# A change to a kernel

A Trainium2 kernel in raw Bass. Each change is traced through the code before it is run; then its result is given, and at the end why.

## The inputs

The reference program's inputs, by name, type and shape:

~~~text
x: float32 [3125, 256]
src: int32 [53125]
dst: int32 [53125]
edge_weight: float32 [53125]
L0_gnn_W0: float32 [128, 256]
L0_gnn_b0: float32 [128]
L0_gnn_W1: float32 [128, 128]
L0_gnn_b1: float32 [128]
L0_mix_wq: float32 [256, 256]
L0_mix_wk: float32 [256, 256]
L0_mix_wv: float32 [256, 256]
L0_mix_wo: float32 [256, 256]
L0_mix_bo: float32 [256]
L0_mix_ln_k_g: float32 [64]
L0_mix_ln_k_b: float32 [64]
L0_mix_ln_v_g: float32 [64]
L0_mix_ln_v_b: float32 [64]
L0_ffn_gate_w: float32 [256, 8]
L0_ffn_gate_b: float32 [8]
L0_ffn_w1: float32 [8, 256, 1024]
L0_ffn_b1: float32 [8, 1024]
L0_ffn_w2: float32 [8, 1024, 256]
L0_ffn_b2: float32 [8, 256]
~~~

## The kernel

This version passes the check below. Parts that the changes do not touch are left out, as marked.

~~~python
from contextlib import ExitStack, contextmanager
import concourse.bass as bass
from concourse import mybir
from concourse.alu_op_type import AluOpType as ALU
F32 = mybir.dt.float32
BF16 = mybir.dt.bfloat16
F16 = mybir.dt.float16
I32 = mybir.dt.int32
ACT = mybir.ActivationFunctionType
AX_X = mybir.AxisListType.X
ds = bass.ds
N = 3125
E = 53125
D = 256
H = 128
P = 128
NT = 25
NE = 8
CAPX = 489
XS = 512
RES = 256 + 2
ROW = 256 + RES
NOWHERE = 1 << 20
F = 1024
NH = 8
HD = 64
FMAX = 3.4028234663852886e38
LAST = N - (NT - 1) * P
NP = NT * P
NR = NT + 1
EXTRA = NT
NG = NT * NR
EP = 125
ET = E // EP
WC = 18
C2 = WC // 2
WIN = P * WC
SW = NR * WC
GROUPS = ((0, 2), (2, 6), (6, 16), (16, 25))
KT = 5
OWN = 1024.0
MAGIC = float(1.5 * 2 ** 23)
CHUNK = 391
EPS = 1e-5
NWL = 11
XG = ((0, 7), (7, 13), (13, 19), (19, 25))
LG = ((0, 7), (7, 25))
STRIPS = [list(range(4 * k, 4 * k + 4)) for k in range(5)] + [[20, 21, 22], [23, 24]]
NS = len(STRIPS)
UNITS = [[(j, s) for s in STRIPS[k]] for k in range(NS - 1) for j in range(NT)]
UNITS += [[(j, s) for j in range(i, min(i + 2, NT)) for s in STRIPS[-1]] for i in range(0, NT, 2)]
NU = len(UNITS)
ENDW = P + LAST
ENDN = 14
NC = 32
LEAD = NT
ROOT_SEED = float(0x5F3759DF)
Z1 = STRIPS[:NS - 2] + [[20, 21], [22], [23, 24]]
NZ = len(Z1)
GATES = Z1[:NZ - 2] + [[22, 23, 24]]
NGT = len(GATES)
DOTS, DOT_TILES = 4, 2
WARM = 11
SPLIT = 25
Z_ENDS = [[min(5 * k + 5, NC) for k in range(NS)], [NC + 5 * k + 5 for k in range(NZ - 3)] + [NC + SPLIT + 1, NC + SPLIT + 6, NC + SPLIT + 8]]
def gate_of(k):
    return min(k, NGT - 1)
def freed(g):
    return g + 1 if g < NC + SPLIT else g + 2
def strip_of(u):
    return min(u // NT, NS - 1)
def width(tiles):
    return sum(P if t < NT - 1 else LAST for t in tiles)
def strip_with(t):
    return min(t // 4, NS - 2) if t < STRIPS[-1][0] else NS - 1
def chunk_of(u):
    return u // 5 if u < NT * (NS - 1) else NC - 2 + (u - NT * (NS - 1)) // (ENDN // 2)
def first_unit(n):
    return 5 * n if n < NC - 2 else NT * (NS - 1) + (n - NC + 2) * (ENDN // 2)
def last_unit(n):
    return first_unit(n + 1) - 1 if n < NC - 1 else NU - 1
def place_of(u):
    return u % 5 * 512 if u < NT * (NS - 1) else (u - first_unit(chunk_of(u))) * 2 * ENDW
def chunk_width(n):
    return 5 * 512 if n < NC - 2 else ENDW * (ENDN if n == NC - 2 else NT - ENDN)
def strip_end(k):
    return NT * (k + 1) - 1 if k < NS - 1 else NU - 1
KV_LAG = 5
HOT_IT, BUILD_IT, APPLY_IT = 2, 3, 4
HN_AT = {}
# ... lines 91 to 93 left out
MIX_AT = {40 + 4 * _m: _m for _m in range(NT - 3)}
KV_AT, T1_AT, M_AT, FOUND_AT = 33, 37, 39, 60
def ge(eng, semaphore, value):
    if not isinstance(value, int) or value > 0:
        eng.wait_ge(semaphore, value)
def graph_program(nc, a, out):
    ctx = ExitStack()
    with ctx:
        def sb(name, shape, dt=F32):
            return ctx.enter_context(nc.sbuf_tensor(name, shape, dt))
        def sem(name):
            return ctx.enter_context(nc.semaphore(name))
        def dram(name, shape, dt=F32):
            return nc.dram_tensor(name, shape, dt, kind="Internal").ap()
# ... lines 108 to 110 left out
        XX = sb("XX", [P, NT, ROW])
        XN, X1 = XX[:, :, 0:D], XX[:, :, D:2 * D]
        kp, ids = XX[:, :, 2 * D], XX[:, :, 2 * D + 1].bitcast(I32)
        XT = sb("XT", [P, 2, NP])
        HB = sb("HB", [P, NT, D])
        RY = sb("RY", [P, 6450])
        RING = sb("RING", [P, 5, 2560])
        W = sb("W", [P, 4096])
# ... lines 119 to 138 left out
        Y = RY[:, 3250:6450].rearrange("p (t n) -> p t n", n=H)
        ohk = [RY[:, 3250 + 1152 * i:4402 + 1152 * i].bitcast(BF16) for i in range(2)]
        V = W[:, 0:2340].bitcast(BF16).rearrange("p (b n) -> p b n", b=2)
# ... lines 142 to 167 left out
        KC = [ring[:, 5120 + 512 * i:5632 + 512 * i] for i in range(5)] + [RY[:, 5554:6066]]
# ... lines 169 to 198 left out
        tile_no = sb("tile_no", [P, NT])
        ones_f = sb("ones_f", [P, P])
        ident = sb("ident", [P, P])
        ident_b = sb("ident_b", [P, P], BF16)
        own_b = sb("own_b", [P, P], BF16)
        before = sb("before", [P, P], BF16)
# ... lines 205 to 223 left out
        M = W[:, 3364:3876].rearrange("p (c n) -> p c n", c=2)
# ... lines 225 to 229 left out
        OHS = gate[:, 100:204].bitcast(BF16).rearrange("p (t e) -> p t e", e=NE)
# ... lines 231 to 248 left out
        ps = ctx.enter_context(nc.psum_tensor("ps", [P, 8, 512], F32))
        BUILD = (0, 1)
        ACC = 3
        KVACC = 2
        RANK = 5
        MISC = 6
        PROD = 7
        HNB = 5
        MIXB = 6
        TURN = (2, 7)
        mix_bank = lambda m: MIXB if m < NT - 2 else ACC + m - (NT - 2)
        XTB = 3
        LGB = 5
        CNB = 6
# ... lines 263 to 276 left out
        s_tot0 = sem("s_tot0")
        s_base = sem("s_base")
        s_win = [sem(f"s_win{g}") for g in range(len(GROUPS))]
        s_dve = sem("s_dve")
# ... lines 281 to 386 left out
        def more_rounds(eng):
            count = eng.value_load(rounds[0:1, 0:1], min_val=1, max_val=2)
            with eng.If(count > 1):
                with eng.Fori(1, count) as k:
                    yield k
        block = ctx.enter_context(nc.Block())
        @block.sync
        def _(sp):
# ... lines 395 to 399 left out
            def window(g, j):
                first = sp.value_load(base_i[0:1, ds(j, 1)], min_val=0, max_val=E - WIN)
                for to, name in ((src_w, "src"), (dst_w, "dst"), (val_w, "edge_weight")):
                    sp.dma_start(to[:, ds(j * WC, WC)], a[name][ds(first, WIN)].rearrange("(p c) -> p c", c=WC)).then_inc(s_win[g], 16)
# ... lines 404 to 434 left out
            with more_rounds(sp):
# ... lines 436 to 445 left out
                def put(c, jj, last):
                    j = c * 5 + jj
                    sp.wait_ge(m_add, j + 2)
                    sp.dma_start(wide[:, ds(c, 1), :, jj * 512:(jj + 1) * 512].rearrange("k a p n -> (a p) k n"),
                                 e_tile[:, 0:6 * 512].rearrange("p (k n) -> p k n", k=6)).then_inc(m_store, 16)
                    if last:
                        to = adj_dram[30 + j // ENDN, :, j % ENDN * ENDW:(j % ENDN + 1) * ENDW]
                    else:
                        to = adj_dram[30][:, ds(c * 5 * ENDW + jj * ENDW, ENDW)]
                    sp.dma_start(to, e_tile[:, STRIPS[-1][0] * P:STRIPS[-1][0] * P + ENDW]).then_inc(m_store, 16)
                    sp.wait_ge(m_store, j * 32 + 32)
                    sp.sem_inc(m_kept, 1)
# ... lines 458 to 460 left out
                for c in range(2, 5):
                    for jj in range(5):
                        put(c, jj, True)
                with sp.Fori(0, 6) as k:
                    for c in range(5):
# ... lines 466 to 473 left out
            def weights(e, s):
                for q in range(4):
                    sp.dma_start(w1s[s][32 * q:32 * q + 32, :, :], a["L0_ffn_w1"][ds(e, 1), q * HD:(q + 1) * HD, :].rearrange("a (c i) f -> i (a c) f", i=32)).then_inc(s_wl[s], 16)
                sp.dma_start(w2s[s], a["L0_ffn_w2"][ds(e, 1), :, :].rearrange("a (c p) f -> p (a c) f", p=P)).then_inc(s_wl[s], 16)
            def tokens(e, s, quarters=(0, 1, 2, 3)):
                blocks = xbuf_dram[ds(e * XS, XS), :].rearrange("(b j) (q f) -> q j b f", j=32, q=4)
                for q in quarters:
                    sp.dma_start(xbs[32 * q:32 * q + 32, s, :, :], blocks[q]).then_inc(s_tok[s], 16)
            def kept_rows(e, s):
                sp.dma_start(rbs[:, s, :, :], rbuf_dram[ds(e * XS, XS), :].rearrange("(c p) f -> p c f", p=P)).then_inc(s_res[s], 16)
            def before(t0, t1):
                last = min(t1, NT - 1)
                sp.dma_start(out[t0 * P:last * P, :].rearrange("(t p) d -> p t d", p=P), X1[:, t0:last, :]).then_inc(s_pre, 16)
                if t1 == NT:
                    sp.dma_start(out[last * P:N, :], X1[0:LAST, last, :]).then_inc(s_pre, 16)
# ... lines 489 to 531 left out
        def _(gp):
            gp.iota(ints[:, 0:NT], pattern=[[P, NT]], base=0, channel_multiplier=0).then_inc(s_const, 1)
            gp.memset(ones_f[:, :], 1.0).then_inc(s_const, 1)
            gp.memset(X1[:, NT - 1, :], 0.0).then_inc(s_zero, 1)
            gp.iota(ids, pattern=[[P, NT]], base=0, channel_multiplier=1).then_inc(s_zero, 1)
# ... lines 537 to 540 left out
            gp.wait_ge(s_const, 2)
            gp.affine_select(out=before_f, in_=ones_f[:, :], compare_op=ALU.is_gt, fill=0.0,
                             base=0, pattern=[[1, P]], channel_multiplier=-1).then_inc(s_const, 1)
            gp.affine_select(out=ident[:, :], in_=ones_f[:, :], compare_op=ALU.is_equal, fill=0.0,
                             base=0, pattern=[[1, P]], channel_multiplier=-1).then_inc(s_const, 1)
            gp.affine_select(out=upto[:, :], in_=ones_f[:, :], compare_op=ALU.is_ge, fill=0.0,
                             base=0, pattern=[[1, P]], channel_multiplier=-1).then_inc(s_const, 1)
            gp.wait_ge(s_const, 9)
# ... lines 549 to 588 left out
            def scatter(k):
                gp.wait_ge(s_slot, k + 1)
                gp.wait_ge(s_xn2, k + 1)
                for j in GATES[k]:
                    gp.indirect_dma_start(xbuf_dram[:, :], bass.IndirectOffsetOnAxis(ap=sidx[:, j:j + 1], axis=0),
                                          XX[:, j, 0:D], None, bounds_check=NE * XS - 1, oob_is_err=False).then_inc(s_disp, 16)
            def scatter_rest(k):
                gp.wait_ge(s_prob, k + 1)
                for j in GATES[k]:
                    n = P if j < NT - 1 else LAST
                    gp.indirect_dma_start(rbuf_dram[:, :], bass.IndirectOffsetOnAxis(ap=sidx[0:n, j:j + 1], axis=0),
                                          XX[0:n, j, D:ROW], None, bounds_check=NE * XS - 1, oob_is_err=False).then_inc(s_dres, 16)
# ... lines 601 to 615 left out
        def _(act):
            half = lambda name: a[name].rearrange("(r p) n -> p r n", p=P)
            act.wait_ge(s_const, 2)
            nc.scalar.activation(rsum[:, 0, 0:1], ones_f[:, 0:1], ACT.Sqrt)
            act.dma_start(X1[:, 0:XG[0][1], :], a["x"][0:XG[0][1] * P, :].rearrange("(j p) d -> p j d", p=P)).then_inc(s_x[0], 16)
            act.dma_start(wk_n, half("L0_mix_wk")).then_inc(s_kvw, 16)
            act.dma_start(wv_n, half("L0_mix_wv")).then_inc(s_kvw, 16)
            act.wait_ge(s_const, 9)
            nc.scalar.copy(before[:, :], before_f).then_inc(s_constb, 1)
            nc.scalar.copy(ident_b[:, :], ident[:, :]).then_inc(s_constb, 1)
            nc.scalar.activation(own_b[:, :], ident[:, :], ACT.Copy, scale=OWN).then_inc(s_constb, 1)
            nc.scalar.copy(upto_b[:, :], upto[:, :]).then_inc(s_constb, 1)
            def others_out():
                act.wait_ge(s_wt, 2)
                for to, bank in ((woT, ps[:, 3, :].rearrange("p (r n) -> p r n", r=2)), (W0T[:, :, :], ps[:, 4, 0:2 * P].rearrange("p (r n) -> p r n", r=2)),
                                 (W1T[:, :], ps[:, 4, 2 * P:3 * P]), (b1T[:, :, :], ps[:, 4, 3 * P:3 * P + 64].rearrange("p (f e) -> p f e", e=NE))):
                    nc.scalar.copy(to, bank).then_inc(s_wtc, 1)
            def roots(g):
                t = slice(*LG[g])
                act.wait_ge(s_var, g + 1)
                nc.scalar.activation(lnr[:, t], lnb[:, t], ACT.Sqrt).then_inc(s_root, 1)
            def normal(j):
                act.wait_ge(s_rstd, 1 if j < LG[0][1] else 2)
                nc.scalar.activation(XN[:, j, :], X1[:, j, :], ACT.Identity, bias=lnb[:, j:j + 1], scale=lnr[:, j:j + 1]).then_inc(s_xn, 1)
            def cast(g):
                t0, t1 = GROUPS[g]
                n, m = slice(t0 * WC, t1 * WC), slice(0, (t1 - t0) * WC)
                act.wait_ge(s_win[g], 16 * 3 * (t1 - t0))
                act.wait_ge(s_prepared, g)
                nc.scalar.copy(srcf[:, m], src_w[:, n]).then_inc(s_cast, 1)
                nc.scalar.copy(dstf[:, m], dst_w[:, n]).then_inc(s_cast, 1)
                nc.scalar.copy(pay[:, t0 * C2:t1 * C2, 2, :], val_w[:, n].rearrange("p (c i) -> p c i", i=2)).then_inc(s_cast, 1)
            def turned(j):
                act.wait_ge(s_turned, j + 1)
                nc.scalar.copy(XT[:, :, j * P:(j + 1) * P], ps[:, MISC, D:2 * D].rearrange("p (c n) -> p c n", c=2)).then_inc(s_xt, 1)
            def squares(m):
                g, i = m // KT, m % KT
                act.wait_ge(s_prod, m + 1)
                ge(act, s_khat, m - 5)
                nc.scalar.copy(KC[m % 6], ps[:, PROD, :])
                ge(act, s_sq, m)
                for h in range(NH):
                    head = nc.scalar.activation(sq[:, h * HD:(h + 1) * HD], ps[:, PROD, h * HD:(h + 1) * HD], ACT.Square,
                                                accum_out=hvar[:, g % 2, i * NH + h:i * NH + h + 1])
                head.then_inc(s_sq, 1)
            def paired(j):
                b = j % 2
                act.wait_ge(s_scan, j + 1)
                ge(act, s_pay, j - 1)
                nc.scalar.copy(ohp[b].rearrange("p (c s i) -> p s c i", s=NR, i=2), ohs[b].rearrange("p (s c i) -> p s c i", c=C2, i=2)).then_inc(s_ohp, 1)
            def kept(j):
                act.wait_ge(s_slotted, j + 1)
                nc.scalar.copy(recs[:, :, j * NR:(j + 1) * NR], ps[:, MISC, 0:5 * NR].rearrange("p (f s) -> p f s", f=5)).then_inc(s_recrd, 1)
            def weigh(u):
                act.wait_ge(s_hot, u + 1)
                act.wait_ge(s_wsum, u + 1)
                for i, (j, s) in enumerate(UNITS[u]):
                    last = nc.scalar.activation(hot[u % 4][:, 0, i, :], hot[u % 4][:, 0, i, :], ACT.Copy, scale=recs[:, 2, j * NR + s:j * NR + s + 1])
                last.then_inc(s_wgt, 1)
            def evac(u):
                n, at = chunk_of(u), place_of(u)
                w = width(s for _, s in UNITS[u])
                if u == first_unit(n) and n >= 2:
                    act.wait_ge(s_ast[n % 2], 16 * (n // 2))
                    act.wait_ge(s_app, last_unit(n - 2) + 1)
                act.wait_ge(s_bmm, u + 1)
                nc.scalar.copy(RING[:, n % 2, at:at + w], ps[:, u % 2, 0:w]).then_inc(s_bev, 1)
                if u == last_unit(n):
                    act.wait_ge(s_bev, u + 1)
                    w = chunk_width(n)
                    act.dma_start(adj_dram[n, :, 0:w], RING[:, n % 2, 0:w]).then_inc(s_ast[n % 2], 16)
            def strip_out(k):
                w = width(STRIPS[k])
                act.wait_ge(s_app, strip_end(k) + 1)
                ge(act, s_hnt, 4 * (k - 1))
                nc.scalar.copy(hTs[k % 2][:, 0, 0:w], ps[:, ACC, 0:w]).then_inc(s_hevA, 1)
# ... lines 692 to 726 left out
            def zout(l, k):
                w = width((STRIPS, Z1)[l][k])
                act.wait_ge(s_zc, Z_ENDS[l][k])
                ge(act, s_zt[l], k - 1)
                if l == 0:
                    nc.scalar.activation(zts[k % 2][:, 0:w], ps[:, k % 2, 0:w], ACT.Identity, bias=cols[:, 0:1]).then_inc(s_zev[l], 1)
                else:
                    nc.scalar.copy(zts[k % 2][:, 0:w], ps[:, k % 2, 0:w]).then_inc(s_zev[l], 1)
            def ex(l, k):
                act.wait_ge(s_nm[l], k + 1)
                ge(act, s_sm[0] if l == 0 else s_sum[1], k - 1)
                for i in range(len((STRIPS, Z1)[l][k])):
                    src = ps[:, TURN[k % 2], i * P:(i + 1) * P] if l == 0 else ebuf[k % 2][:, i, :]
                    last = nc.scalar.activation(ebuf[k % 2][:, i, :], src, ACT.Exp, bias=nmx[:, k % 2, i:i + 1], accum_out=rsum[:, k % 2, i:i + 1])
                last.then_inc(s_ex[l], 1)
            def tanh(l, k):
                w = len((STRIPS, Z1)[l][k])
                act.wait_ge(s_sum[l], k + 1)
                nc.scalar.activation(tbuf[k % 2][:, 0:w, :], tbuf[k % 2][:, 0:w, :], ACT.Tanh).then_inc(s_tanh[l], 1)
            def xtout(k):
                g = gate_of(k)
                act.wait_ge(s_gturn, k + 1)
                ge(act, s_lg, g - 1)
                n, i0 = len(Z1[k]), Z1[k][0] - GATES[g][0]
                if k < DOTS:
                    n, i0 = n - DOT_TILES, DOT_TILES
                for b in range(i0 // 2, (i0 + n + 1) // 2):
                    i, w = max(i0, 2 * b), min(i0 + n, 2 * b + 2)
                    last = nc.scalar.copy(xtb[g % 2][:, i:w, :], ps[:, XTB + b, (i - 2 * b) * D:(w - 2 * b) * D].rearrange("p (t n) -> p t n", n=D))
                last.then_inc(s_xtb, 1)
            def exp8(k):
                t = slice(GATES[k][0], GATES[k][-1] + 1)
                act.wait_ge(s_tb, k + 1)
                nc.scalar.activation(ta8[:, t, :], tb8[:, t, :], ACT.Exp).then_inc(s_exp8, 1)
# ... lines 761 to 792 left out
            def hidden(e):
                for f in range(8):
                    act.wait_ge(s_hid, 8 * e + f + 1)
                    if f == 0:
                        ge(act, s_y, 4 * e)
                    nc.scalar.activation(hmT[:, f, 0:CAPX], ps[:, 2 + f % 3, 0:CAPX], ACT.Relu, bias=b1T[:, f, e:e + 1]).then_inc(s_hidv, 1)
# ... lines 799 to 804 left out
        def _(dve):
            v = nc.vector
            chain = [0]
            def link(ins):
                chain[0] += 1
                ins.then_inc(s_dve, 1)
                dve.wait_ge(s_dve, chain[0])
            def variance(t):
                me, se, mo, so = bst[:, t, 1], bst[:, t, 2], bst[:, t, 4], bst[:, t, 5]
                link(v.tensor_tensor(lnm[:, t], me, mo, ALU.add))
                link(v.tensor_scalar(lnm[:, t], lnm[:, t], 0.5, None, ALU.mult))
                link(v.tensor_tensor(lna[:, t], me, mo, ALU.subtract))
                link(v.scalar_tensor_tensor(out=lna[:, t], in0=lna[:, t], scalar=0.25, in1=lna[:, t], op0=ALU.mult, op1=ALU.mult))
                link(v.tensor_tensor(lnb[:, t], se, so, ALU.add))
                link(v.scalar_tensor_tensor(out=lnb[:, t], in0=lnb[:, t], scalar=1.0 / D, in1=lna[:, t], op0=ALU.mult, op1=ALU.add))
                v.tensor_scalar(lnb[:, t], lnb[:, t], EPS, None, ALU.add).then_inc(s_var, 1)
            def rstd(t, roots):
                dve.wait_ge(s_root, roots)
                link(v.reciprocal(lna[:, t], lnr[:, t]))
                link(v.tensor_tensor(lna[:, t], lna[:, t], lnb[:, t], ALU.mult))
                link(v.tensor_tensor(lnr[:, t], lnr[:, t], lna[:, t], ALU.add))
                link(v.tensor_scalar(lnr[:, t], lnr[:, t], 0.5, None, ALU.mult))
                link(v.reciprocal(lnr[:, t], lnr[:, t]))
# ... lines 828 to 843 left out
            dve.wait_ge(s_blk, 3)
            v.tensor_tensor(cen, blk, ident[:, :], ALU.add).then_inc(s_cen, 1)
            v.tensor_scalar(fresh, ints[:, 900:900 + SW], 1.0, None, ALU.min)
            def gate_constants():
                v.tensor_scalar(iota_e[:, :], ints[:, 32:32 + NE], 1.0 / NE, None, ALU.mult)
                v.tensor_scalar(last_e[:, :], ints[:, 32:32 + NE], float(XS), float(CAPX - 1), ALU.mult, ALU.add)
                link(v.memset(base_b[:, :], 0.0))
                v.tensor_scalar(base_b[0:1, :], ints[0:1, 32:32 + NE], float(XS), None, ALU.mult)
                v.memset(base_b[32:33, :], -1.0)
                v.memset(zpad[:, :], 0.0)
                v.engine_nop().then_inc(s_constv, 1)
                dve.wait_ge(s_constv, 1)
# ... lines 856 to 883 left out
            def spread(j):
                b = j % 2
                ge(dve, s_rank, j - 1)
                ge(dve, s_ohp, j - 1)
                g = grp[:, j * WC:(j + 1) * WC]
                link(v.tensor_tensor(ohs[b].rearrange("p (s c) -> p s c", c=WC), iota_s.rearrange("p (s c) -> p s c", c=WC),
                                     g.unsqueeze(1).to_broadcast([P, NR, WC]), ALU.is_equal))
                v.tensor_tensor_scan(out=scan[b], data0=fresh, data1=ohs[b], initial=0.0, op0=ALU.mult, op1=ALU.add).then_inc(s_scan, 1)
# ... lines 892 to 906 left out
            def head_var(g):
                dve.wait_ge(s_sq, KT * (g + 1))
                v.tensor_scalar(hvar[:, g % 2, :], hvar[:, g % 2, :], 1.0 / HD, EPS, ALU.mult, ALU.add).then_inc(s_hvar, 1)
            def head_scale(g):
                dve.wait_ge(s_hroot, g + 1)
                r = hrs[:, g % 2, :]
                link(v.reciprocal(hta[:, :], r))
                link(v.tensor_tensor(hta[:, :], hta[:, :], hvar[:, g % 2, :], ALU.mult))
                link(v.tensor_tensor(r, r, hta[:, :], ALU.add))
                link(v.tensor_scalar(r, r, 0.5, None, ALU.mult))
                v.reciprocal(r, r).then_inc(s_hscale, 1)
                dve.wait_ge(s_hscale, g + 1)
            def normed(m):
                ge(dve, s_kvt, m - 1)
                ge(dve, s_vsum, m - 1)
                g, i = m // KT, m % KT
                v.tensor_tensor(khat[m % 2][:, :, 0:P].rearrange("p g (h d) -> p g h d", d=HD), KC[m % 6].rearrange("p (g h d) -> p g h d", g=4, d=HD),
                                hrs[:, g % 2, i * NH:(i + 1) * NH].rearrange("p (g h) -> p g h", g=4).unsqueeze(3).to_broadcast([P, 4, 2, HD]), ALU.mult).then_inc(s_khat, 1)
# ... lines 925 to 952 left out
            def strip_out(k):
                w = width(STRIPS[k])
                dve.wait_ge(s_app, strip_end(k) + 1)
                ge(dve, s_hnt, 4 * (k - 1))
                v.tensor_copy(hTs[k % 2][:, 1, 0:w], ps[:, ACC + 1, 0:w]).then_inc(s_hevD, 1)
            def hn_out(t):
                dve.wait_ge(s_hnt, t + 1)
                v.tensor_copy(HB[:, t, :], ps[:, HNB, 0:D])
                v.tensor_copy(Y[:, t, :], ps[:, HNB, D:D + H]).then_inc(s_hrd, 1)
            def mixed(m):
                dve.wait_ge(s_mixp, m + 1)
                dve.wait_ge(s_bo, m + 1)
                v.tensor_tensor(X1[:, m, :], X1[:, m, :], ps[:, mix_bank(m), 0:D], ALU.add).then_inc(s_mrd, 1)
# ... lines 966 to 969 left out
            def kv_scaled(c):
                dve.wait_ge(s_kvt, NT)
                dve.wait_ge(s_vtot, 1)
                k2 = heads(kvp[:, c, :])
                link(v.tensor_tensor(k2, heads(ps[:, KVACC, c * (P + 1):c * (P + 1) + P]), g_v, ALU.mult))
                link(v.tensor_copy(kvc[:, c:c + 1], ps[:, KVACC, c * (P + 1) + P:(c + 1) * (P + 1)]))
                link(v.tensor_scalar(kv_t, b_v, kvc[:, c:c + 1], None, ALU.mult))
                link(v.tensor_tensor(k2, k2, kv_t, ALU.add))
                link(v.tensor_scalar(k2, k2, cols[:, 1:2], None, ALU.mult))
            def kv_summed(c):
                k2 = heads(kvp[:, c, :])
                link(v.tensor_tensor(kv_t, heads(ps[:, PROD, c * P:(c + 1) * P]), g_v, ALU.mult))
                link(v.tensor_scalar(kv_u, b_v, float(N), None, ALU.mult))
                link(v.tensor_tensor(kv_t, kv_t, kv_u, ALU.add))
                link(v.tensor_scalar(kv_t, kv_t, cols[:, 2:3], None, ALU.mult))
                link(v.tensor_tensor(k2, k2, kv_t, ALU.add))
                link(v.tensor_scalar(k2, k2, 1.0 / N, None, ALU.mult))
                v.memset(kvp[0:HD, c, HD:P], 0.0).then_inc(s_kvp, 1)
                v.memset(kvp[HD:P, c, 0:HD], 0.0).then_inc(s_kvp, 1)
            def stats(x):
                dve.wait_ge(s_x[x], 16 if XG[x][1] < NT else 32)
                for j in range(*XG[x]):
                    v.bn_stats(bst[:, j, :], X1[:, j, :]).then_inc(s_stats, 1)
            def variances(g):
                dve.wait_ge(s_stats, LG[g][1])
                variance(slice(*LG[g]))
            def scales(g):
                t = slice(*LG[g])
                rstd(t, g + 1)
                v.scalar_tensor_tensor(out=lnb[:, t], in0=lnm[:, t], scalar=-1.0, in1=lnr[:, t], op0=ALU.mult, op1=ALU.mult).then_inc(s_rstd, 1)
# ... lines 1000 to 1085 left out
                    dve.wait_ge(m_prep, j + 2)
                dve.sem_inc(m_hev, 1)
                dve.sem_inc(m_hrd, 1)
                def strip(k, w, chunks):
                    dve.wait_ge(m_app, chunks)
                    v.tensor_copy(hTs[0][:, :, 0:w * P], ps[:, ACC:ACC + 2, 0:w * P]).then_inc(m_hev, 1)
                    for i in range(w):
                        t = k * 4 + i
                        dve.wait_ge(m_hnt, t + 1)
                        v.tensor_copy(HB[:, ds(t, 1), :].rearrange("p a n -> p (a n)"), ps[:, HNB, 0:D])
                        v.tensor_copy(Y[:, ds(t, 1), :].rearrange("p a n -> p (a n)"), ps[:, HNB, D:D + H]).then_inc(m_hrd, 1)
                with dve.Fori(0, NS - 1) as k:
                    strip(k, 4, k * 5 + 6)
                strip(NS - 1, 1, 33)
                dve.wait_ge(m_hrd, NT + 1)
            for k in range(NS):
                b, n = k % 2, len(STRIPS[k])
                t = slice(STRIPS[k][0], STRIPS[k][0] + n)
                dve.wait_ge(s_zt[0], k + 1)
                v.tensor_reduce(nmx[:, b, 0:n], ps[:, TURN[b], 0:n * P].rearrange("p (t n) -> p t n", n=P), AX_X, ALU.max, negate=True).then_inc(s_nm[0], 1)
                dve.wait_ge(s_ex[0], k + 1)
                link(v.reciprocal(rrec[:, b, 0:n], rsum[:, b, 0:n]))
                v.tensor_tensor(S0[:, t, :], ebuf[b][:, 0:n, :], rrec[:, b, 0:n].unsqueeze(2).to_broadcast([P, n, P]), ALU.mult).then_inc(s_sm[0], 1)
                dve.wait_ge(s_sm[0], k + 1)
                v.tensor_tensor(tbuf[b][:, 0:n, :], S0[:, t, :], HB[:, t, 0:H], ALU.add).then_inc(s_sum[0], 1)
                dve.wait_ge(s_tanh[0], k + 1)
                link(v.tensor_tensor(X1[:, t, 0:H], X1[:, t, 0:H], tbuf[b][:, 0:n, :], ALU.add))
            span = lambda k: slice(Z1[k][0], Z1[k][-1] + 1)
            block_of = lambda k: slice(GATES[k][0], GATES[k][-1] + 1)
            def biased(k):
                b, n = k % 2, len(Z1[k])
                dve.wait_ge(s_zt[1], k + 1)
                link(v.tensor_tensor(ebuf[b][:, 0:n, :], ps[:, TURN[b], 0:n * P].rearrange("p (t n) -> p t n", n=P),
                                     gb1_b[:, :].unsqueeze(1).to_broadcast([P, n, P]), ALU.add))
                v.tensor_reduce(nmx[:, b, 0:n], ebuf[b][:, 0:n, :], AX_X, ALU.max, negate=True).then_inc(s_nm[1], 1)
            def summed(k):
                b, n = k % 2, len(Z1[k])
                dve.wait_ge(s_ex[1], k + 1)
                link(v.reciprocal(rrec[:, b, 0:n], rsum[:, b, 0:n]))
                for i, j in enumerate(Z1[k]):
                    last = v.scalar_tensor_tensor(out=tbuf[b][:, i, :], in0=ebuf[b][:, i, :], scalar=rrec[:, b, i:i + 1], in1=HB[:, j, H:D],
                                                  op0=ALU.mult, op1=ALU.add)
                last.then_inc(s_sum[1], 1)
            def finished(k):
                b, n, t = k % 2, len(Z1[k]), span(k)
                dve.wait_ge(s_tanh[1], k + 1)
                v.tensor_tensor(X1[:, t, H:D], X1[:, t, H:D], tbuf[b][:, 0:n, :], ALU.add).then_inc(s_x1, 1)
            def moments(k):
                dve.wait_ge(s_x1, k + 1)
                for j in Z1[k]:
                    last = v.bn_stats(bst[:, j, :], X1[:, j, :])
                link(last)
                for j in Z1[k]:
                    last = v.bn_aggr(mv[:, j, :], bst[:, j, :])
                link(last)
            def root(k):
                t = block_of(k)
                var, y, q = nr[:, 0, t], nr[:, 1, t], nr[:, 2, t]
                link(v.tensor_scalar(var, mv[:, t, 1], EPS, None, ALU.add))
                link(v.tensor_scalar(q.bitcast(I32), var.bitcast(I32), 1, None, ALU.logical_shift_right))
                link(v.tensor_scalar(y.bitcast(I32), q.bitcast(I32), -1.0, ROOT_SEED, ALU.mult, ALU.add))
                for _ in range(3):
                    link(v.tensor_tensor(q, y, y, ALU.mult))
                    link(v.scalar_tensor_tensor(out=q, in0=q, scalar=-0.5, in1=var, op0=ALU.mult, op1=ALU.mult))
                    link(v.scalar_tensor_tensor(out=y, in0=q, scalar=1.5, in1=y, op0=ALU.add, op1=ALU.mult))
            def chosen(k):
                n, t = len(GATES[k]), block_of(k)
                wide = lambda x: x.unsqueeze(2).to_broadcast([P, n, NE])
                each = lambda x: x.unsqueeze(1).to_broadcast([P, n, NE])
                best, eid = rt[:, 0, t], rt[:, 1, t]
                tb, tc = tb8[:, t, :], tc8[:, 0:n, :]
                dve.wait_ge(s_lg, k + 1 if k < NGT - 1 else NZ)
                if k < DOTS:
                    dotted = slice(GATES[k][0], GATES[k][DOT_TILES])
                    v.tensor_tensor(tb8[:, dotted, :], tb8[:, dotted, :], gate_b[:, :].unsqueeze(1).to_broadcast([P, DOT_TILES, NE]), ALU.add)
                for i, j in list(enumerate(GATES[k]))[DOT_TILES if k < DOTS else 0:]:
                    last = v.scalar_tensor_tensor(out=tb8[:, j, :], in0=ps[:, LGB, i * NE:(i + 1) * NE], scalar=nr[:, 1, j:j + 1], in1=gate_b[:, :],
                                                  op0=ALU.mult, op1=ALU.add)
                last.then_inc(s_lgr, 1)
                dve.wait_ge(s_lgr, k + 1)
                link(v.tensor_reduce(best, tb, AX_X, ALU.max))
                v.tensor_tensor(tb, tb, wide(best), ALU.subtract).then_inc(s_tb, 1)
                dve.wait_ge(s_tb, k + 1)
                link(v.scalar_tensor_tensor(out=tc, in0=tb, scalar=0.0, in1=each(iota_e[:, :]), op0=ALU.is_lt, op1=ALU.add))
                link(v.tensor_reduce(eid, tc, AX_X, ALU.min))
                if n > 3:
                    link(v.tensor_tensor(OH8[:, t, :], each(iota_e[:, :]), wide(eid), ALU.is_equal))
                    prefix(k)
                    v.engine_nop().then_inc(s_one8, 1)
                else:
                    v.tensor_tensor(OH8[:, t, :], each(iota_e[:, :]), wide(eid), ALU.is_equal).then_inc(s_one8, 1)
                    dve.wait_ge(s_one8, k + 1)
            def prefix(k):
                for j in GATES[k]:
                    link(v.tensor_tensor(OHS[:, j + 1, :], OHS[:, j, :], OH8[:, j, :], ALU.add))
            def normal(k):
                for j in GATES[k]:
                    last = v.tensor_scalar(XN[:, j, :], X1[:, j, :], mv[:, j, 0:1], nr[:, 1, j:j + 1], ALU.subtract, ALU.mult)
                last.then_inc(s_xn2, 1)
            def slotted(k):
                n, t = len(GATES[k]), block_of(k)
                tc, td = tc8[:, 0:n, :], td8[:, 0:n, :]
                dve.wait_ge(s_cnt, k + 1)
                place = ps[:, CNB, 0:n * NE].rearrange("p (t e) -> p t e", e=NE)
                link(v.tensor_tensor(tc, place, last_e[:, :].unsqueeze(1).to_broadcast([P, n, NE]), ALU.is_gt))
                v.scalar_tensor_tensor(out=td, in0=tc, scalar=1.0e6, in1=place, op0=ALU.mult, op1=ALU.add).then_inc(s_cntr, 1)
                dve.wait_ge(s_cntr, k + 1)
                link(v.tensor_tensor(td, td, OH8[:, t, :], ALU.mult))
                v.tensor_reduce(sidx[:, t], td, AX_X, ALU.max).then_inc(s_slot, 1)
            def prob(k):
                t = block_of(k)
                dve.wait_ge(s_exp8, k + 1)
                link(v.tensor_reduce(rt[:, 2, t], ta8[:, t, :], AX_X, ALU.add))
                v.reciprocal(kp[:, t], rt[:, 2, t]).then_inc(s_prob, 1)
            def dots(k):
                dve.wait_ge(s_xn2, k + 1)
                for j in GATES[k][:DOT_TILES]:
                    for e in range(NE):
                        link(v.scalar_tensor_tensor(out=junk, in0=XN[:, j, :], scalar=1.0, in1=gwT[:, e, :], op0=ALU.mult, op1=ALU.mult, accum_out=tb8[:, j, e:e + 1]))
            link(v.memset(OHS[:, 0, :], 0.0))
            dve.wait_ge(s_gwb, 16)
            link(v.tensor_copy(gwT.rearrange("p e (t r) -> p t r e", t=16), gwb))
            for k in range(1, NZ - 2):
                if k >= 2:
                    chosen(k - 2)
                biased(k - 1)
                summed(k - 1)
                finished(k - 1)
                moments(k - 1)
                root(k - 1)
                if k >= 2:
                    slotted(k - 2)
                    prob(k - 2)
                normal(k - 1)
                if k - 1 < DOTS:
                    dots(k - 1)
            ka, kb, kc = NZ - 3, NZ - 2, NZ - 1
            biased(ka)
            summed(ka)
            chosen(ka - 1)
            finished(ka)
            moments(ka)
            root(ka)
            slotted(ka - 1)
            prob(ka - 1)
            normal(ka)
            biased(kb)
            summed(kb)
            chosen(ka)
            finished(kb)
            prefix(ka)
            moments(kb)
            slotted(ka)
            biased(kc)
            summed(kc)
            finished(kc)
            moments(kc)
            root(NGT - 1)
            t = block_of(NGT - 1)
            v.scalar_tensor_tensor(out=nr[:, 3, t], in0=mv[:, t, 0], scalar=-1.0, in1=nr[:, 1, t], op0=ALU.mult, op1=ALU.mult).then_inc(s_nb, 1)
            chosen(NGT - 1)
            slotted(NGT - 1)
            prob(ka)
            prob(NGT - 1)
            def yblock(e, s):
                for c in range(4):
                    n = min(P, CAPX - c * P)
                    y = ybs[0:n, s, c, :]
                    prob = rbs[0:n, s, c, D:D + 1]
                    if e >= 2 and c == 0:
                        dve.wait_ge(s_out[s], 16 * 4 * (e // 2))
                    link(v.tensor_scalar(y, b2_b[0:n, e * D:(e + 1) * D], prob, None, ALU.mult))
                    dve.wait_ge(s_y, 4 * e + c + 1)
                    v.scalar_tensor_tensor(out=y, in0=ps[0:n, 5 + c % 2, 0:D], scalar=prob, in1=y, op0=ALU.mult, op1=ALU.add).then_inc(s_yv, 1)
                    dve.wait_ge(s_yv, 4 * e + c + 1)
                    v.tensor_scalar(over[0:n, :], y, FMAX, None, ALU.is_gt)
                    link(v.tensor_scalar(nanm[0:n, :], y, 0.0, 0.0, ALU.mult, ALU.not_equal))
                    link(v.scalar_tensor_tensor(out=over[0:n, :], in0=y, scalar=-FMAX, in1=over[0:n, :], op0=ALU.is_lt, op1=ALU.subtract))
                    v.scalar_tensor_tensor(out=over[0:n, :], in0=over[0:n, :], scalar=-10000.0, in1=rbs[0:n, s, c, 0:D], op0=ALU.mult, op1=ALU.add)
                    link(v.copy_predicated(y, nanm[0:n, :], zpad[0:n, :].to_broadcast([n, D])))
                    v.tensor_tensor(y, y, over[0:n, :], ALU.add).then_inc(s_row, 1)
            def columns(e, s):
                dve.wait_ge(s_tok[s], 64 * (e // 2 + 1))
                for c in range(2):
                    v.transpose(xbT[:, s, c, :], xbs[:, s, :, 32 * c:32 * c + 32]).then_inc(s_xbv, 1)
            columns(0, 0)
            columns(1, 1)
            dve.wait_ge(s_b2, 16)
            for e in range(NE):
                dve.wait_ge(s_res[e % 2], 16 * (e // 2 + 1))
                yblock(e, e % 2)
                if e + 2 < NE:
                    columns(e + 2, e % 2)
        @block.tensor
        def _(pe):
            def flip(dst, src, n=P):
                return nc.tensor.transpose(dst, src, ident[0:n, 0:n])
            pe.wait_ge(s_const, 9)
            pe.wait_ge(s_cnt0, 1)
            nc.tensor.matmul(ps[0:1, 0, 0:NT], ones_f[0:EP, 0:1], cnt, start=True, stop=True).then_inc(s_tot0, 1)
            pe.wait_ge(s_kvw, 32)
            pe.wait_ge(s_cen, 1)
            for w, name in enumerate((wk_n, wv_n)):
                for r in range(2):
                    for c in range(2):
                        last = nc.tensor.matmul(ps[:, 4 + c, w * D + r * P:w * D + (r + 1) * P], name[:, r, c * P:(c + 1) * P], cen, start=True, stop=True)
            last.then_inc(s_wt, 1)
            def others():
                pe.wait_ge(s_wt5, 16 * 5)
                for r in range(2):
                    for c in range(2):
                        flip(ps[:, 3, c * D + r * P:c * D + (r + 1) * P], wo_n[:, r, c * P:(c + 1) * P])
                for c in range(2):
                    flip(ps[:, 4, c * P:(c + 1) * P], W0_n[:, c * P:(c + 1) * P])
                flip(ps[:, 4, 2 * P:3 * P], W1_n)
                for f in range(8):
                    last = flip(ps[:, 4, 3 * P + f * NE:3 * P + (f + 1) * NE], b1_n[:, f * P:(f + 1) * P], NE)
                last.then_inc(s_wt, 1)
            pe.wait_ge(s_constb, 4)
            pe.wait_ge(s_fill, 4)
            pe.wait_ge(s_constv, 1)
            pe.wait_ge(s_base, 1)
            def ranks(j):
                b = j % 2
                sc = scan[b].rearrange("p (s c) -> p s c", c=WC)
                pe.wait_ge(s_scan, j + 1)
                ge(pe, s_ranked, j)
                o = ps[:, RANK, 0:SW]
                nc.tensor.matmul(o, before[:, :], sc[:, :, WC - 1:WC].to_broadcast([P, NR, WC]), start=True, stop=False)
                nc.tensor.matmul(o, ident_b[:, :], scan[b], start=False, stop=False)
                nc.tensor.matmul(o, own_b[:, :], ohs[b], start=False, stop=True).then_inc(s_rank, 1)
            def slots(j):
                b = j % 2
                k = ohk[b].rearrange("p (c k i) -> p c k i", k=P, i=2)
                p = V[:, b, :].rearrange("p (c f s i) -> p c f s i", f=5, s=NR, i=2)
                pe.wait_ge(s_pay, j + 1)
                ge(pe, s_recrd, j)
                for c in range(WC):
                    last = nc.tensor.matmul(ps[:, MISC, 0:5 * NR], k[:, c // 2, :, c % 2], p[:, c // 2, :, :, c % 2], start=(c == 0), stop=(c == WC - 1))
                last.then_inc(s_slotted, 1)
            def turn(m):
                pe.wait_ge(s_xn, m + 1)
                ge(pe, s_xt, m)
                ge(pe, s_recrd, m - 1)
                flip(ps[:, MISC, D:D + P], XN[:, m, 0:P])
                flip(ps[:, MISC, D + P:2 * D], XN[:, m, P:2 * P]).then_inc(s_turned, 1)
            def product(m):
                pe.wait_ge(s_xt, m + 1)
                ge(pe, s_sq, m)
                for c in range(2):
                    last = nc.tensor.matmul(ps[:, PROD, :], XT[:, c, m * P:(m + 1) * P], wkvT[:, c, :], start=(c == 0), stop=(c == 1))
                last.then_inc(s_prod, 1)
            def kvprod(m):
                pe.wait_ge(s_khat, m + 1)
                k = khat[m % 2]
                for c in range(2):
                    last = nc.tensor.matmul(ps[:, KVACC, c * (P + 1):(c + 1) * (P + 1)], k[:, c, 0:P], k[:, 2 + c, :], start=(m == 0 and c == 0), stop=True, skip_group_check=True)
                last.then_inc(s_kvt, 1)
            def build(u):
                o = ps[:, u % 2, :]
                h = hot[u % 4]
                ge(pe, s_bev, u - 1)
                pe.wait_ge(s_wgt if u < LEAD else s_hot, u + 1)
                for i, (j, s) in enumerate(UNITS[u]):
                    c = width(g for _, g in UNITS[u][:i])
                    w = width([s])
                    last = nc.tensor.matmul(o[:, c:c + w], h[:, 0, i, :], h[:, 1, i, 0:w], start=True, stop=(j != s))
                    if j == s:
                        last = nc.tensor.matmul(o[:, c:c + w], h[:, 0, 4, :], h[:, 1, 4, 0:w], start=False, stop=True)
                last.then_inc(s_bmm, 1)
            def apply(u):
                k = strip_of(u)
                w = width(STRIPS[k])
                at = RING[:, chunk_of(u) % 2, place_of(u):]
                pe.wait_ge(s_bev, u + 1)
                if UNITS[u][0][0] == 0:
                    ge(pe, s_hevA, k)
                    ge(pe, s_hevD, k)
                for i, j in enumerate(sorted({j for j, _ in UNITS[u]})):
                    for dd in range(2):
                        last = nc.tensor.matmul(ps[:, ACC + dd, 0:w], XN[:, j, dd * H:(dd + 1) * H], at[:, i * w:(i + 1) * w], start=(j == 0), stop=True, skip_group_check=True)
                last.then_inc(s_app, 1)
            def hidden_node(t):
                k = strip_with(t)
                pe.wait_ge(s_hevA, k + 1)
                pe.wait_ge(s_hevD, k + 1)
                ge(pe, s_hrd, t)
                nodes(hTs[k % 2], t - STRIPS[k][0])
                last_of_nodes[0].then_inc(s_hnt, 1)
            last_of_nodes = [None]
            def nodes(ht, i):
                c0, c1 = (ht[:, c, i * P:(i + 1) * P] for c in range(2))
                flip(ps[:, HNB, 0:P], c0)
                flip(ps[:, HNB, P:2 * P], c1)
                nc.tensor.matmul(ps[:, HNB, D:D + H], c0, W0T[:, 0, :], start=True, stop=False, skip_group_check=True)
                last_of_nodes[0] = nc.tensor.matmul(ps[:, HNB, D:D + H], c1, W0T[:, 1, :], start=False, stop=True, skip_group_check=True)
            def mix(m):
                pe.wait_ge(s_mv, 1)
                if m < NT - 2:
                    ge(pe, s_mrd, m)
                for c in range(2):
                    last = nc.tensor.matmul(ps[:, mix_bank(m), 0:D], XT[:, c, m * P:(m + 1) * P], M[:, c, :], start=(c == 0), stop=(c == 1))
                last.then_inc(s_mixp, 1)
            turn(0)
            pe.wait_ge(s_wtc, 2)
            for it in range(NU + 4):
                if it < NT:
                    product(it)
                if it < NT:
                    ranks(it)
                if it == 2:
                    others()
                if it == APPLY_IT:
                    pe.wait_ge(s_wtc, 6)
                if 1 <= it <= NT:
                    slots(it - 1)
                if it == FOUND_AT + 1:
                    pe.wait_ge(s_found, 1)
                    pe.wait_ge(s_mv, 1)
                    for c in range(2):
                        nc.tensor.matmul(ps[:, PROD, NE:2 * NE], ones_f[:, :], gate_w[:, c, :], start=(c == 0), stop=(c == 1))
                    nc.tensor.matmul(ps[0:1, PROD, 0:1], found[:, :], ones_f[:, 0:1], start=True, stop=True).then_inc(s_found, 1)
                if 0 <= it - BUILD_IT < NU:
                    build(it - BUILD_IT)
                if it + 1 < NT:
                    turn(it + 1)
                if KV_LAG <= it < NT + KV_LAG:
                    kvprod(it - KV_LAG)
                if it == NT + KV_LAG:
                    pe.wait_ge(s_vsum, NT)
                    pe.wait_ge(s_sq, NT)
                    nc.tensor.matmul(ps[:, PROD, 0:D], ones_f[:, :], vacc, start=True, stop=True).then_inc(s_vtot, 1)
                if it == T1_AT:
                    pe.wait_ge(s_kvp, 4)
                    for c in range(2):
                        last = nc.tensor.matmul(ps[:, MIXB, c * D:(c + 1) * D], kvp[:, c, :], wq_n[:, c, :], start=True, stop=True)
                    last.then_inc(s_t1, 1)
                if it == M_AT:
                    pe.wait_ge(s_t1v, 1)
                    for i in range(2):
                        for c in range(2):
                            last = nc.tensor.matmul(ps[:, PROD, i * D:(i + 1) * D], t1s[:, c, i * P:(i + 1) * P], woT[:, c, :], start=(c == 0), stop=(c == 1))
                    last.then_inc(s_m, 1)
                if 0 <= it - APPLY_IT < NU:
                    apply(it - APPLY_IT)
                if it in HN_AT:
                    hidden_node(HN_AT[it])
                if it in MIX_AT:
                    mix(MIX_AT[it])
            mix(NT - 3)
            hidden_node(NT - 2)
            mix(NT - 2)
            hidden_node(NT - 1)
            mix(NT - 1)
            with more_rounds(pe):
                pe.wait_ge(s_hrd, NT)
                pe.wait_ge(s_mrd, NT)
                pe.sem_inc(m_mm, 1)
                pe.sem_inc(m_app, 1)
                def edges(start):
                    for q in range(8):
                        last = nc.tensor.matmul(ps[:, q, 0:CHUNK], e_dot, e_row[:, q * CHUNK:(q + 1) * CHUNK], start=start, stop=True, skip_group_check=True)
                    last.then_inc(m_mm, 1)
                with pe.Fori(0, NT) as j:
                    pe.wait_ge(m_add, j + 1)
                    pe.wait_ge(m_pair, j * ET + 1)
                    edges(True)
                    with pe.Fori(1, ET) as c:
                        pe.wait_ge(m_pair, j * ET + c + 1)
                        edges(False)
                pe.wait_ge(m_add, NT + 1)
                def rows(w, tiles, loaded, across=512, first=0):
                    pe.wait_ge(m_chunk, loaded)
                    for i, j in enumerate(tiles):
                        for dd in range(2):
                            last = nc.tensor.matmul(ps[:, ACC + dd, 0:w], XN[:, j, dd * H:(dd + 1) * H], e_chunk[:, i * across + first:i * across + first + w],
                                                    start=(j == 0), stop=True, skip_group_check=True)
                    last.then_inc(m_app, 1)
                def outs(k, w):
                    pe.wait_ge(m_hev, k + 2)
                    for i in range(w):
                        pe.wait_ge(m_hrd, k * 4 + i + 1)
                        nodes(hTs[0], i)
                        last_of_nodes[0].then_inc(m_hnt, 1)
                with pe.Fori(0, NS - 1) as k:
                    pe.wait_ge(m_hev, k + 1)
                    for c in range(5):
                        rows(512, range(c * 5, c * 5 + 5), (k * 5 + c + 1) * 16)
                    outs(k, 4)
                pe.wait_ge(m_hev, NS)
                rows(LAST, range(0, ENDN), 31 * 16, ENDW, P)
                rows(LAST, range(ENDN, NT), 32 * 16, ENDW, P)
                outs(NS - 1, 1)
                pe.wait_ge(m_hrd, NT + 1)
            def strip(l, k, inserts):
                tiles = (STRIPS, Z1)[l][k]
                w = width(tiles)
                o = ps[:, k % 2, 0:w]
                first, across, per = tiles[0] % 4 * P, 4 * P, 5
                if tiles == STRIPS[-1]:
                    first, across, per = 0, ENDW, ENDN
                shared, again = l == 1 and k == NZ - 3, l == 1 and k == NZ - 2
                if k >= 2:
                    pe.wait_ge(s_zev[l], k - 1)
                elif l == 0:
                    pe.wait_ge(s_bev, NU)
                else:
                    pe.wait_ge(s_zev[0], NS - 1 + k % 2)
                for j in range(NT):
# ... lines 1495 to 1503 left out
                    last = nc.tensor.matmul(o, (Y if l == 0 else S0)[:, j, :], RING[:, slot_of[g % 5], i * across + first:i * across + first + w],
                                            start=(j == 0), stop=(j == NT - 1), skip_group_check=True)
                    if j == NT - 1 or i == per - 1 and not shared:
                        last.then_inc(s_zc, 1)
                    for f in inserts.get(j, ()):
                        f()
            def turns(l, k):
                b = k % 2
                pe.wait_ge(s_zev[l], k + 1)
                if k >= 2:
                    pe.wait_ge(s_ex[0] if l == 0 else s_nm[1], k - 1)
                elif l == 1:
                    pe.wait_ge(s_ex[0], NS - 1 + k % 2)
                for i in range(len((STRIPS, Z1)[l][k])):
                    o, z = ps[:, TURN[b], i * P:(i + 1) * P], zts[b][:, i * P:(i + 1) * P]
                    last = flip(o, z) if l == 0 else nc.tensor.matmul(o, z, W1T[:, :], start=True, stop=True)
                last.then_inc(s_zt[l], 1)
            def gate_turn(k):
                pe.wait_ge(s_x1, k + 1)
                ge(pe, s_xtb, k)
                for j in Z1[k][DOT_TILES if k < DOTS else 0:]:
                    i = j - GATES[gate_of(k)][0]
                    for c in range(2):
                        last = flip(ps[:, XTB + i // 2, i % 2 * D + c * P:i % 2 * D + (c + 1) * P], X1[:, j, c * P:(c + 1) * P])
                last.then_inc(s_gturn, 1)
            def logits(k):
                g = gate_of(k)
                pe.wait_ge(s_xtb, k + 1)
                pe.wait_ge(s_gwc, 2)
                ge(pe, s_lgr, g)
                for j in Z1[k][DOT_TILES if k < DOTS else 0:]:
                    i = j - GATES[g][0]
                    for c in range(2):
                        last = nc.tensor.matmul(ps[:, LGB, i * NE:(i + 1) * NE], xtb[g % 2][:, i, c * P:(c + 1) * P], gate_w[:, c, :], start=(c == 0), stop=(c == 1))
                last.then_inc(s_lg, 1)
            def counts(k):
# ... lines 1540 to 1543 left out
                onehot = lambda m: OH8[:, t0:t0 + m, :].rearrange("p t e -> p (t e)")
                nc.tensor.matmul(o, upto_b[:, :], onehot(n), start=True, stop=False, skip_group_check=True)
                if n > 3:
                    sums = OHS[:, t0:t0 + n, :].rearrange("p t e -> p (t e)")
                else:
                    sums = OHS[:, t0:t0 + 1, :].to_broadcast([P, n, NE])
                    for i in range(1, n):
                        nc.tensor.matmul(ps[:, CNB, i * NE:n * NE], ones_b[:, :], onehot(n - i), start=False, stop=False, skip_group_check=True)
                nc.tensor.matmul(o, ones_b[:, :], base_b[:, :].unsqueeze(1).to_broadcast([P, n, NE]), start=False, stop=False, skip_group_check=True)
                nc.tensor.matmul(o, ones_b[:, :], sums, start=False, stop=True, skip_group_check=True).then_inc(s_cnt, 1)
            def later(f, *args):
                return lambda: f(*args)
# ... lines 1556 to 1576 left out
            def up(e, s):
                pe.wait_ge(s_wl[s], 80 * (e // 2 + 1))
                for f in range(8):
                    ge(pe, s_hidv, 8 * e + f - 2)
                    for c in range(2):
                        if f == 0:
                            pe.wait_ge(s_xbv, 2 * e + c + 1)
                        last = nc.tensor.matmul(ps[:, 2 + f % 3, 0:CAPX], w1s[s][:, c, f * P:(f + 1) * P], xbT[:, s, c, 0:CAPX],
                                                start=(c == 0), stop=(c == 1))
                    last.then_inc(s_hid, 1)
            def down(e, s):
                for c in range(4):
                    n = min(P, CAPX - c * P)
                    ge(pe, s_yv, 4 * e + c - 1)
                    o = ps[0:n, 5 + c % 2, 0:D]
                    for f in range(8):
                        if c == 0:
                            pe.wait_ge(s_hidv, 8 * e + f + 1)
                        last = nc.tensor.matmul(o, hmT[:, f, c * P:c * P + n], w2s[s][:, f, :], start=(f == 0), stop=(f == 7))
                    last.then_inc(s_y, 1)
            for _ in range(WARM):
                nc.tensor.matmul(ps[:, XTB + 1, :], ident[:, :], S0[:, 0:4, :], start=True, stop=True)
            pe.wait_ge(s_slot, NGT)
            for e in range(NE):
                up(e, e % 2)
                down(e, e % 2)
_INS = ["x", "src", "dst", "edge_weight", "L0_gnn_W0", "L0_gnn_b0", "L0_gnn_W1", "L0_gnn_b1", "L0_mix_wq", "L0_mix_wk", "L0_mix_wv",
        "L0_mix_wo", "L0_mix_bo", "L0_mix_ln_k_g", "L0_mix_ln_k_b", "L0_mix_ln_v_g", "L0_mix_ln_v_b", "L0_ffn_gate_w", "L0_ffn_gate_b",
        "L0_ffn_w1", "L0_ffn_b1", "L0_ffn_w2", "L0_ffn_b2"]
def kernel(**inputs):
# ... lines 1607 to 1611 left out
    for name in _INS:
        v = np.ascontiguousarray(inputs[name])
        arrays[f"in_{name}"] = v
        aps[name] = nc.dram_tensor(f"in_{name}", v.shape, mybir.dt.from_np(v.dtype), kind="ExternalInput").ap()
    out = nc.dram_tensor("out_0", (N, D), F32, kind="ExternalOutput").ap()
# ... lines 1617 to 1620 left out
~~~

## The check

Each version is built for the chip and then run in the instruction-level simulator with its race detector on. The run must end, and the outputs must be finite and agree with the reference within bounds. A version can fail by a data race, a semaphore race, a deadlock, NaN or inf, wrong values, a read of memory that it has not written, or a refusal by the build. The simulator fills memory that was never written with NaN and refuses most reads of bytes that still belong to an earlier tile. The race detector takes semaphore waits and drains, with what follows from them, as order. Queue order serves between TensorE's matmuls and transposes, except in the row-tile case below; on another engine it does not order a compute instruction's write after an earlier compute instruction's read, whatever the distance. It also counts as data races, when nothing orders them, two engines on one PSUM bank and 32-partition quadrant, reads included; two matmuls from different row tiles of one tiling mode into one bank and quadrant; and two Pool instructions in which different Q7 cores both read or both write the same 16 partitions, the cores being counted from each operand's start partition. A wait on an engine's compute instruction covers its earlier compute instructions. Most reads of SBUF or PSUM bytes last written under another tensor's name are refused, padding included.

## Change 1, to the kernel above

~~~diff
--- before.py
+++ after.py
@@ -1283,6 +1283,8 @@
             pe.wait_ge(s_const, 9)
             pe.wait_ge(s_cnt0, 1)
             nc.tensor.matmul(ps[0:1, 0, 0:NT], ones_f[0:EP, 0:1], cnt, start=True, stop=True).then_inc(s_tot0, 1)
+            for _ in range(5):
+                nc.tensor.matmul(ps[:, 0, 0:P], ident[:, :], ones_f[:, :], start=True, stop=True)
             pe.wait_ge(s_kvw, 32)
             pe.wait_ge(s_cen, 1)
             for w, name in enumerate((wk_n, wv_n)):
@@ -1290,6 +1292,8 @@
                     for c in range(2):
                         last = nc.tensor.matmul(ps[:, 4 + c, w * D + r * P:w * D + (r + 1) * P], name[:, r, c * P:(c + 1) * P], cen, start=True, stop=True)
             last.then_inc(s_wt, 1)
+            for _ in range(4):
+                nc.tensor.matmul(ps[:, 0, 0:P], ident[:, :], ones_f[:, :], start=True, stop=True)
             def others():
                 pe.wait_ge(s_wt5, 16 * 5)
                 for r in range(2):
~~~

### Trace

1. The diff, hunk by hunk.
 - Hunk 1: after the `s_tot0` matmul, five matmuls `ps[:, 0, 0:P]` with stationary `ident`, moving `ones_f`, `start=True, stop=True`, and no semaphore.
 - Hunk 2: after `last.then_inc(s_wt, 1)`, four more of the same into bank 0, columns 0 to 127, all 128 partitions.
 - No new buffer, tag or semaphore.

2. Operands: are they legal and written? `ident` and `ones_f` are [P, P] fp32 in SBUF. The output is 128 fp32 columns, 512 bytes, inside one 2 KiB bank. `ones_f` comes from `gp.memset(ones_f[:, :], 1.0).then_inc(s_const, 1)`, and `ident` from the `affine_select` with `.then_inc(s_const, 1)`. The tensor block opens with `pe.wait_ge(s_const, 9)`. ScalarE waits for the same 9 before it reads `ident`, so the count covers it. Both are written before the first new matmul, and nothing printed rewrites them. This closes.

3. Semaphores: is any count shifted? The new instructions carry no `then_inc`. `s_tot0` still receives 1 and `s_wt` still receives 1 from `last`, which was bound before hunk 2's loop. No wait changes its value. No deadlock or semaphore race arises from the diff.

4. PE neighbours on bank 0. The preceding matmul writes `ps[0:1, 0, 0:NT]`: partition 0, columns 0 to 24, 100 bytes. The new ones write partitions 0 to 127, columns 0 to 127, so they include those 100 bytes. TensorE matmuls complete in program order, so write after write between these matmuls, whose stationary operands both start at partition 0 (one row tile), is ordered. The total exists only between the first matmul's completion and the first new matmul's write.

5. Who uses the total? `s_tot0` is incremented on that matmul's completion so that another engine may take `ps[0:1, 0, 0:NT]`. The lines that read it are left out. The Trainium skill's PSUM page says that neither GpSimd nor DMA can reach PSUM and that TensorE cannot read it. The consumer can therefore only be VectorE or ScalarE, reading bank 0, quadrant 0, after `s_tot0` reaches 1. The result goes towards `base_i`, which `window` loads with `sp.value_load(base_i[0:1, ds(j, 1)], ...)`; the PE's own `pe.wait_ge(s_base, 1)` fits the end of that chain.

6. Is hunk 1 held back until that read is over? Run by hand: `s_const` 9, `s_cnt0` 1, matmul, `s_tot0` becomes 1, then trips 0, 1, 2, 3, 4 into bank 0. Between the `s_tot0` matmul and trip 0 there is no wait at all. The next waits are `pe.wait_ge(s_kvw, 32)` and `pe.wait_ge(s_cen, 1)`, both after trip 4. `pe.wait_ge(s_base, 1)` stands much later. The earlier waits came before the total existed, so they cannot imply that it has been read. Nothing orders the reader against the five writes.

7. What that means on the machine: the reader is released by the same completion after which the PE is free to write. The first new matmul overwrites columns 0 to 24 of partition 0, where each column of `ident` times ones gives 1.0. The reader may therefore find 1.0 in place of a count. Even at disjoint columns, a TensorE write and another engine's read on one bank and 32-partition quadrant conflict, by the Trainium skill's PSUM page. The bytes overlap here as well.

8. Hunk 2: is it also open? It follows `s_cen` at 1, from VectorE's `v.tensor_tensor(cen, blk, ident[:, :], ALU.add).then_inc(s_cen, 1)`. If the reader is VectorE and sits earlier in its queue, that wait would cover the read. Those VectorE lines are left out, so this stays undecided. The finding does not need it.

9. Later users of bank 0: `build(0)` writes `ps[:, 0, :]` with `start=True` from `BUILD_IT`, after the new matmuls in PE order. `evac(0)` waits `s_bmm` at 1, which covers earlier PE work. Bits left by the new matmuls are cleared by `start=True`. The weight products go to banks 4 and 5, away from bank 0. No further fault here.

10. Weighing: operands, semaphores and later bank 0 users hold. Hunk 1 lets five PE writes run against the read of the total in bank 0 with no wait between, and that holds on every schedule. Wrong window bases could follow, but the unordered access is met first. The only reservation is that the reader's own line is left out. The forecast is a data race on PSUM bank 0.

Verdict before the run: it fails with a data race (chance of passing: 4 in 100).

### Result

The version failed with a data race.

~~~text
PsumBankConflict: PSUM bank conflict (core 0): DVE READ(ps) and the earlier PE WRITE(ps) both use PSUM bank 0, partitions 0-31, and nothing orders them: the earlier instruction is PE instruction #6 and engine DVE is only synchronized with PE instructions through #1.
Prior Instruction I-6098 :  PE Matmult out=[dt.float32@ps_set:[[4096, 128], [1, 128]]] in=[dt.float32@ones_f_set:[[128, 128], [1, 128]], dt.float32@ident_set:[[128, 128], [1, 128]]] start_tensor_calc=True stop_tensor_calc=True tile_size=(128, 128) tile_position=(0, 0) 
Current Instruction I-2940 : DVE TensorScalarPtr wait:S[s_tot0]>=1 out=[dt.float32@W_set+900:[[4096, 1], [1, 25]]] in=[dt.float32@ps_set:[[4096, 1], [1, 25]], 25, -25] op0=AluOpType.mult reverse0=False op1=AluOpType.add reverse1=False apply_transpose=False is_tensor_scalar_addr=False is_scalar_tensor_tensor=False is_tensor_tensor_scan=False negate_second_output=False  update:S[s_dve]++1
~~~

## Trying a fix

Step 6 found it. PE #6 is trip 4 of `range(5)`; DVE, released by `s_tot0` at #1, reads partition 0, columns 0 to 24. The repair must part the writes from this read: `PROD` is unused until `product(0)`. Step 8 leaves the second loop open, so it moves too.

~~~diff
--- before.py
+++ after.py
@@ -1285,5 +1285,5 @@
             nc.tensor.matmul(ps[0:1, 0, 0:NT], ones_f[0:EP, 0:1], cnt, start=True, stop=True).then_inc(s_tot0, 1)
             for _ in range(5):
-                nc.tensor.matmul(ps[:, 0, 0:P], ident[:, :], ones_f[:, :], start=True, stop=True)
+                nc.tensor.matmul(ps[:, PROD, 0:P], ident[:, :], ones_f[:, :], start=True, stop=True)
             pe.wait_ge(s_kvw, 32)
             pe.wait_ge(s_cen, 1)
@@ -1294,5 +1294,5 @@
             last.then_inc(s_wt, 1)
             for _ in range(4):
-                nc.tensor.matmul(ps[:, 0, 0:P], ident[:, :], ones_f[:, :], start=True, stop=True)
+                nc.tensor.matmul(ps[:, PROD, 0:P], ident[:, :], ones_f[:, :], start=True, stop=True)
             def others():
                 pe.wait_ge(s_wt5, 16 * 5)
~~~

Bank 0 keeps the total until VectorE has read it, as in the passing kernel. All nine extra writes land in bank 7, whose first printed reader waits for `s_prod`, after `product(0)` has overwritten all 512 columns with a starting matmul in the same PE queue. No count or allocation changes. The remaining risk is a left-out early access by VectorE or ScalarE to bank 7, which is unlikely, since nothing printed fills it before `product(0)`. Chance of passing: 95 in 100.

The patched version passed the check.

The run reported no access in conflict with the nine extra writes in bank 7; the patch was not run on a chip. The patch cures the fault for the first loop by separating the banks, adds no wait and keeps all nine matmuls. That `PROD` is unused before `product(0)` rests partly on left-out VectorE and ScalarE lines. The move of the second loop was not tested alone, so its need is not proven.

## Why change 1 failed

The deciding rule, from the Trainium skill's PSUM page and the check, is that two engines on one bank and 32-partition quadrant need an order; a semaphore that announces a result does not say that it has been read. Before the change, no PE write into bank 0 followed the total until `build(0)`, which stands behind `pe.wait_ge(s_base, 1)`. A chip would be harmed where the accesses overlap in time (`PSUM_COLLISION`, wrong reads, by that page), or where a write of 1.0 lands before the read; not run on a chip.

The trace in hindsight. The forecast was right, and step 6 decided it. Step 5 inferred a VectorE or ScalarE reader from left-out lines; the message settles it as VectorE. Step 7 is borne out on bank, quadrant and columns 0 to 24; its 1.0 fits `ident` times ones, though no run shows that value read. Step 8 left the second loop undecided because VectorE lines are left out; the message names only a write of the first loop, so that doubt stays open. The patched version has neither loop in bank 0.

To carry over. When warm-up matmuls are added after a matmul whose PSUM result another engine reads, check that they write a bank, or quadrants of one, with no unordered access by another engine, or that the PE is ordered after that read before it writes the same bank and quadrant.
